# Rework of the semaphore bookkeeping across the image loop: starting credits for the ring releases, a buffer-free semaphore for the output store, and removal of waits held to be redundant

A Trainium2 kernel in raw Bass, reviewed for correctness before it was run.

## The reference

~~~python
import numpy as np
import jax
import jax.numpy as jnp
def _softmax(x, axis=-1):
    return jax.nn.softmax(x, axis=axis)
def _gelu(x):
    return jax.nn.gelu(x, approximate=True)
def _silu(x):
    return jax.nn.silu(x)
def _sigmoid(x):
    return jax.nn.sigmoid(x)
def _layernorm(x, axis=-1, eps=1e-05):
    m = jnp.mean(x, axis=axis, keepdims=True)
    v = jnp.var(x, axis=axis, keepdims=True)
    return (x - m) / jnp.sqrt(v + eps)
def _scatter_add(tgt, idx, src, axis=0):
    return tgt.at[idx].add(src)
def _segment_sum(src, seg, n):
    return jax.ops.segment_sum(src, seg, n)
kernel_name = 'mk_conv_attn_hybrid_d2_conv_nchw128_r2_78ef41'
def setup_inputs(seed: int=0):
    np.random.seed(seed)
    _w = jnp.asarray
    def _rec_inputs():
        import jax
        import jax.numpy as jnp
        _gk = jax.random.key(seed)
        x = -0.0005207 + 1.001 * jax.random.normal(jax.random.fold_in(_gk, 1), (4, 64, 32, 32), jnp.float32)
        return x
    x = _rec_inputs()
    def _L0_conv_setup():
        import jax, jax.numpy as jnp
        import numpy as np
        B, C, H, W = (4, 64, 32, 32)
        MEDIA_C = 32
        key = jax.random.key(seed)
        ks = jax.random.split(key, 5)
        return {'x': jax.random.normal(ks[0], (B, C, H, W), dtype=jnp.float32), 'wq': jax.random.normal(ks[1], (MEDIA_C, C), dtype=jnp.float32) * (1.0 / np.sqrt(C)), 'wk': jax.random.normal(ks[2], (MEDIA_C, C), dtype=jnp.float32) * (1.0 / np.sqrt(C)), 'wv': jax.random.normal(ks[3], (MEDIA_C, C), dtype=jnp.float32) * (1.0 / np.sqrt(C)), 'wo': jax.random.normal(ks[4], (C, MEDIA_C), dtype=jnp.float32) * (1.0 / np.sqrt(MEDIA_C))}
    _L0_conv_all = _L0_conv_setup()
    _L0_conv_in = {k: v for k, v in _L0_conv_all.items() if k in ('wq', 'wk', 'wv', 'wo')}
    del _L0_conv_all
    def _L1_attn_setup():
        import jax, jax.numpy as jnp
        import numpy as np
        key = jax.random.key(seed)
        inputs = jax.random.normal(key, (4, 2048, 64), dtype=jnp.float32)
        return {'inputs': inputs}
    _L1_attn_all = _L1_attn_setup()
    _L1_attn_in = {k: v for k, v in _L1_attn_all.items() if k in ()}
    del _L1_attn_all
    def _L1_ffn_setup():
        import jax, jax.numpy as jnp
        import numpy as np
        B, N, D, C, E, K = (8, 4096, 64, 64, 8, 2)
        key = jax.random.key(seed)
        k0, k1, k2 = jax.random.split(key, 3)
        x = jax.random.normal(k0, (B, N, D), dtype=jnp.float32)
        router_w = jax.random.normal(k1, (D, E), dtype=jnp.float32) * 0.05
        router_b = jnp.zeros((E,), dtype=jnp.float32)
        expert_w = jax.random.normal(k2, (E, D, C), dtype=jnp.float32) * (1.0 / np.sqrt(D))
        expert_b = jnp.zeros((E, C), dtype=jnp.float32)
        return {'x': x, 'router_w': router_w, 'router_b': router_b, 'expert_w': expert_w, 'expert_b': expert_b}
    _L1_ffn_all = _L1_ffn_setup()
    _L1_ffn_in = {k: v for k, v in _L1_ffn_all.items() if k in ('router_w', 'router_b', 'expert_w', 'expert_b')}
    del _L1_ffn_all
    return {'x': x, 'L0_conv_wq': _L0_conv_in['wq'], 'L0_conv_wk': _L0_conv_in['wk'], 'L0_conv_wv': _L0_conv_in['wv'], 'L0_conv_wo': _L0_conv_in['wo'], 'L1_ffn_router_w': _L1_ffn_in['router_w'], 'L1_ffn_router_b': _L1_ffn_in['router_b'], 'L1_ffn_expert_w': _L1_ffn_in['expert_w'], 'L1_ffn_expert_b': _L1_ffn_in['expert_b']}
def reference(x, L0_conv_wq, L0_conv_wk, L0_conv_wv, L0_conv_wo, L1_ffn_router_w, L1_ffn_router_b, L1_ffn_expert_w, L1_ffn_expert_b):
    import jax
    import jax.numpy as jnp
    def _L0_conv_ref(x, wq, wk, wv, wo):
        import jax, jax.numpy as jnp
        import numpy as np
        B, C, H, W = (4, 64, 32, 32)
        MEDIA_C = 32
        b, c, h, w = x.shape
        n = h * w
        xf = x.reshape(b, c, n)
        q = jnp.einsum('mc,bcn->bmn', wq, xf)
        k = jnp.einsum('mc,bcn->bmn', wk, xf)
        v = jnp.einsum('mc,bcn->bmn', wv, xf)
        att = jnp.einsum('bmi,bmj->bij', k, q)
        att = jax.nn.softmax(att, axis=2)
        agg = jnp.einsum('bij,bmj->bmi', att, v)
        out = x + jnp.einsum('cm,bmn->bcn', wo, agg).reshape(b, c, h, w)
        return out
    def _L1_attn_ref(inputs):
        import jax, jax.numpy as jnp
        import numpy as np
        scores = jnp.einsum('bqd,bkd->bqk', inputs, inputs)
        weights = jax.nn.softmax(scores, axis=-1)
        out = jnp.einsum('bqk,bkd->bqd', weights, inputs)
        return out
    def _L1_ffn_ref(x, router_w, router_b, expert_w, expert_b):
        import jax, jax.numpy as jnp
        import numpy as np
        B, N, D, C, E, K = (8, 4096, 64, 64, 8, 2)
        router_probs = jax.nn.softmax(x @ router_w + router_b, axis=-1)
        top_p, top_i = jax.lax.top_k(router_probs, K)
        top_p = top_p / jnp.sum(top_p, axis=-1, keepdims=True)
        expert_out = jnp.einsum('bnd,edc->bnec', x, expert_w) + expert_b
        gathered = jnp.take_along_axis(expert_out, top_i[..., None], axis=2)
        return jnp.einsum('bnk,bnkc->bnc', top_p, gathered)
    def _gn(v, G=32, eps=1e-05):
        B_, C_, H_, W_ = v.shape
        g = v.reshape(B_, G, C_ // G, H_, W_)
        m = jnp.mean(g, axis=(2, 3, 4), keepdims=True)
        s = jnp.var(g, axis=(2, 3, 4), keepdims=True)
        return ((g - m) / jnp.sqrt(s + eps)).reshape(v.shape)
    def _ln_c(v, eps=1e-06):
        m = jnp.mean(v, axis=1, keepdims=True)
        s = jnp.var(v, axis=1, keepdims=True)
        return (v - m) / jnp.sqrt(s + eps)
    def _ln_t(v, eps=1e-05):
        m = jnp.mean(v, axis=-1, keepdims=True)
        s = jnp.var(v, axis=-1, keepdims=True)
        return (v - m) / jnp.sqrt(s + eps)
    def _to_tokens(v):
        B_, C_, H_, W_ = v.shape
        return v.reshape(B_, C_, H_ * W_).transpose(0, 2, 1)
    def _from_tokens(t, like):
        B_, C_, H_, W_ = like.shape
        return t.transpose(0, 2, 1).reshape(B_, C_, H_, W_)
    x = _L0_conv_ref(x, L0_conv_wq, L0_conv_wk, L0_conv_wv, L0_conv_wo)
    t = _to_tokens(x)
    t = t + _L1_attn_ref(_ln_t(t))
    t = t + _L1_ffn_ref(_ln_t(t), L1_ffn_router_w, L1_ffn_router_b, L1_ffn_expert_w, L1_ffn_expert_b)
    x = _from_tokens(t, x)
    return x
_drawn_inputs = setup_inputs
def setup_inputs(seed=0):
    import zlib
    import numpy as np
    out = dict(_drawn_inputs(seed))
    spreads = {'L1_ffn_router_b': (0.0, 0.1), 'L1_ffn_expert_b': (0.0, 0.274)}
    factors = {}
    for name, (base, spread) in spreads.items():
        noise = np.random.default_rng([zlib.crc32(name.encode()), seed]).standard_normal(out[name].shape)
        drawn = base * np.exp(spread * noise) if base else spread * noise
        out[name] = jnp.asarray(drawn.astype(out[name].dtype))
    for name, factor in factors.items():
        out[name] = (out[name] * factor).astype(out[name].dtype)
    return out
~~~

## The kernel before

This version passed the check below.

Parts that the change does not touch are left out, as marked.

~~~python
from contextlib import ExitStack
import concourse.bass as bass
from concourse import mybir
ALU = mybir.AluOpType
ACT = mybir.ActivationFunctionType
AX = mybir.AxisListType
F32 = mybir.dt.float32
F32R = mybir.dt.float32r
F16 = mybir.dt.float16
P = 128
B, C, N, M, E = 4, 64, 1024, 32, 8
CHUNK = 512
T = N // P
EPS = 1e-5
ONE = M
ROW = 3 * M
SHIFT = float(C) / 2
LOWEST = -3.0e38
RING = 3
MX_AT = [[0], [1], [2, 3], [4], [5], [6], [7], []]
FIRST = ["w3", "wo", "q", "k", "vx"] + [f"mx{i}" for i in range(T)] + ["mrow"] + [f"st{j}" for j in range(T)] + ["po"]
BODY = ["q", "k", "vx", "uT"]
LAST = ["uT"]
for j in range(T):
    BODY += [f"s{j}"] + [f"mx{i}" for i in MX_AT[j]] + ["yT-"] * (j == 3)
    LAST += [f"s{j}"] + ["yT-"] * (j == 3)
BODY += ["mrow"]
for j in range(T):
    BODY += [f"st{j}"] + {0: ["oT"], 3: ["wT"], 5: ["rt"], 6: ["e0"], 7: ["e1"]}.get(j, [])
BODY += ["e2", "po", "gT", "e3"]
LAST += ["oT", "wT", "rt", "e0", "gT", "e1", "e2", "e3", "yT"]
assert len(BODY) % RING == 0
def col(tile):
    return (tile % 2) * CHUNK + (tile // 2) * P
def build(nc, x, wq, wk, wv, wo, rw, rb, ew, eb, out):
    ctx = ExitStack()
    with ctx:
        def sb(name, shape, dt=F32):
            return ctx.enter_context(nc.sbuf_tensor(name, shape, dt))
        def sem(name):
            return ctx.enter_context(nc.semaphore(name))
        ident = sb("ident", [P, P])
        ident_h = sb("ident_h", [P, P], F16)
        ident_r = sb("ident_r", [P, P], F32R)
        minus_half = sb("minus_half", [P, T])
# ... lines 46 to 100 left out
        gate = sb("gate", [P, 2 * T, E])
        gate_t = sb("gate_t", [T * E, P])
        prod = sb("prod", [P, 2, 2, E, C])
        half = sb("half", [P, 2, E // 2, C])
# ... lines 105 to 110 left out
        ring = ctx.enter_context(nc.psum_tensor("ring", [P, RING, 2, CHUNK], F32))
        acc1 = ctx.enter_context(nc.psum_tensor("acc1", [P, CHUNK], F32))
        acc2 = ctx.enter_context(nc.psum_tensor("acc2", [P, CHUNK], F32))
        s_fill = sem("ring_filled")
        s_const = sem("const_ready")
        s_pool = sem("pool_step")
        s_shift = sem("shift_ready")
# ... lines 118 to 146 left out
        s_p2 = sem("probs2_ready")
        s_av2 = sem("att2_summed")
        s_att2 = sem("att2_ready")
        s_oT = sem("att2_read")
        s_t2 = sem("rinv2_ready")
        s_tk2 = sem("tok2_ready")
        s_ln2 = sem("ln2_step")
        s_ve2 = sem("var2_ready")
        s_rs2 = sem("rstd2_ready")
        s_w = sem("w_ready")
        s_wr = sem("w_rounded")
        s_ws = sem("w_split")
        s_lg = sem("logits_ready")
        s_top = sem("top2_step")
        s_gap = sem("logit_gap_ready")
        s_eg = sem("gap_exp_ready")
        s_gs = sem("gates_step")
        s_gate = sem("gates_ready")
        s_gt = sem("gates_transposed")
        s_gb = sem("expert_bias_summed")
        s_gbs = sem("ybias_ready")
        s_prod = sem("prods_ready")
        s_half = sem("prods_used")
        s_tree = sem("tree_step")
        s_y = sem("y_ready")
        s_ob = sem("out_ready")
        s_out = sem("out_stored")
        RELEASE = {"w3": (s_wts, 3, 3), "wo": (s_wblk, 2, 2), "q": (s_qks, 2, 1), "k": (s_qks, 2, 2), "vx": (s_vx, 2, 2),
                   "mrow": (s_mrow, 1, 1), "po": (s_po, 1, 1), "uT": (s_z, 2, 2), "oT": (s_oT, 1, 1),
                   "wT": (s_ws, 1, 1), "rt": (s_lg, 1, 1), "gT": (s_gt, 1, 1), "yT": (s_ob, 1, 2), "yT-": (s_ob, 1, 2)}
        RELEASE.update({f"mx{i}": (s_mx, T, i + 1) for i in range(T)})
        RELEASE.update({f"st{j}": (s_p1, T, j + 1) for j in range(T)})
        RELEASE.update({f"s{j}": (s_p2, T, j + 1) for j in range(T)})
        RELEASE.update({f"e{g}": (s_prod, T // 2, g + 1) for g in range(T // 2)})
        NEXT = {"q", "k", "vx", "mrow", "po"} | {f"mx{i}" for i in range(T)} | {f"st{j}" for j in range(T)}
        def release(name, part, i):
            s, per, at = RELEASE[name]
            image = i + (part == "body" and name in NEXT) - (name == "yT-")
            return s, image * per + at
        def place(part, name, i):
            if part == "first":
                idx = FIRST.index(name)
                return idx % RING, idx, (FIRST[idx - RING], "first", 0) if idx >= RING else None
            if part == "body":
                idx = BODY.index(name)
                before = (BODY[idx - RING], "body", i if idx >= RING else i - 1)
                return (len(FIRST) + idx) % RING, len(FIRST) + i * len(BODY) + idx, before
            idx = LAST.index(name)
            before = (LAST[idx - RING], "last", B - 1) if idx >= RING else (BODY[idx - RING], "body", B - 2)
            return (len(FIRST) + idx) % RING, len(FIRST) + (B - 1) * len(BODY) + idx, before
        class Steps:
            def __init__(self, engine, s, per_image, b):
                self.engine, self.s, self.per, self.base, self.n = engine, s, per_image, b * per_image, 0
            def then(self, instruction):
                self.n += 1
                instruction.then_inc(self.s, 1)
                self.engine.wait_ge(self.s, self.base + self.n)
            def end(self):
                assert self.n == self.per, (self.n, self.per)
        block = ctx.enter_context(nc.Block())
        @block.sync
        def _(sp):
            for h in range(2):
                sp.dma_start(xin[h * C:(h + 1) * C, 0, :], x[0].rearrange("c h w -> c (h w)")).then_inc(s_x[0], 16)
                for n, w in enumerate((wq, wk, wv)):
                    sp.dma_start(w3[n * M:(n + 1) * M, h, :], w).then_inc(s_w3, 16)
            sp.wait_ge(s_const, 1)
            for h in range(2):
                sp.dma_start(wo4[:, 2 * h, :], wo).then_inc(s_wol, 16)
            for b in range(1, B):
                for h in range(2):
                    sp.dma_start(xin[h * C:(h + 1) * C, b, :], x[b].rearrange("c h w -> c (h w)")).then_inc(s_x[b], 16)
            for h in range(2):
                sp.dma_start(e_in[h * C:(h + 1) * C, :, :], ew.rearrange("e d c -> d e c")).then_inc(s_ew, 16)
                sp.dma_start(r_in[h * C:(h + 1) * C, :], rw).then_inc(s_ew, 16)
            sp.dma_start(rb_all[:, :], rb.rearrange("(a e) -> a e", a=1).to_broadcast([P, E])).then_inc(s_ew, 16)
            for t in range(T):
                sp.dma_start(eb_in[t * E:(t + 1) * E, :], eb).then_inc(s_ew, 16)
            def store(b, image):
                sp.wait_ge(s_ob, b + 2)
                for h in range(2):
                    sp.dma_start(image[:, h * CHUNK:(h + 1) * CHUNK], ob[h * C:(h + 1) * C, :]).then_inc(s_out, 16)
            flat = out.rearrange("b c h w -> (b c) (h w)")
            with sp.Fori(0, B - 1) as i:
                store(i, flat[bass.ds(i * C, C), :])
            store(B - 1, flat[(B - 1) * C:B * C, :])
            sp.wait_ge(s_out, 2 * 16 * B)
        @block.gpsimd
        def _(pool):
            pool.memset(wo4[:, :, :], 0.0).then_inc(s_const, 1)
            pool.memset(ident[:, :], 0.0).then_inc(s_pool, 1)
            pool.wait_ge(s_pool, 1)
            pool.affine_select(out=ident[:, :], in_=ident[:, :], compare_op=ALU.not_equal, fill=1.0, base=0,
                               pattern=[[-1, P]], channel_multiplier=1).then_inc(s_const, 1)
            pool.memset(nmax[:, :, :].bitcast(F32), 0.0)
            pool.memset(val[:, :, M + 1:C], 0.0)
            pool.memset(val[:, :, ONE:ONE + 1], 1.0).then_inc(s_const, 1)
            pool.memset(wo_blk[:, :, :], 0.0).then_inc(s_const, 1)
            pool.memset(minus_half[:, :], -0.5)
            pool.memset(y[:, :, :], 0.0)
            pool.memset(gate[:, T:2 * T, :], 0.0)
            pool.memset(xin[:, B, :], 0.0)
            for e in range(E):
                last = pool.memset(ramp[:, :, e:e + 1], float(E - e))
            pool.memset(tile_mask[:, :], 1.0).then_inc(s_pool, 1)
            pool.wait_ge(s_pool, 2)
            pool.affine_select(out=tile_mask[:, :], in_=tile_mask[:, :], compare_op=ALU.is_ge, fill=0.0, base=0,
                               pattern=[[-E, T]], channel_multiplier=1).then_inc(s_pool, 1)
            pool.wait_ge(s_pool, 3)
            pool.affine_select(out=tile_mask[:, :], in_=tile_mask[:, :], compare_op=ALU.is_ge, fill=0.0, base=E - 1,
                               pattern=[[E, T]], channel_multiplier=-1).then_inc(s_const, 1)
            def rstd(b, s_ve, s_rs, sm):
                pool.wait_ge(s_ve, b + 1)
                pool.tensor_tensor(sm[:, 3, :], sm[:, 2, :], minus_half[:, :], ALU.pow).then_inc(s_rs, 1)
            def sum_experts(b):
                tree = Steps(pool, s_tree, 2 * (T // 2) + 1, b)
                for g in range(T // 2):
                    if g == 3 and b is not B - 1:
                        rstd(b + 1, s_ve1, s_rs1, sm1)
                    pool.wait_ge(s_prod, (T // 2) * b + g + 1)
                    p = prod[:, g % 2]
                    pool.tensor_tensor(half[:, :, :, :], p[:, :, 0:4, :], p[:, :, 4:8, :], ALU.add).then_inc(s_half, 1)
                    pool.wait_ge(s_half, (T // 2) * b + g + 1)
                    tree.then(pool.tensor_tensor(quart[:, :, :, :], half[:, :, 0:2, :], half[:, :, 2:4, :], ALU.add))
                    tree.then(pool.tensor_tensor(ysum[:, 2 * g:2 * g + 2, :], quart[:, :, 0, :], quart[:, :, 1, :], ALU.add))
                tree.then(pool.tensor_tensor(yres[:, :, :], ysum[:, :, :], tok2[:, :, :], ALU.add))
                tree.end()
                pool.wait_ge(s_gbs, b + 1)
                pool.tensor_tensor(y[:, :, :], yres[:, :, :], ybias[:, :, :], ALU.add).then_inc(s_y, 1)
            rstd(0, s_ve1, s_rs1, sm1)
            with pool.Fori(0, B - 1) as i:
                rstd(i, s_ve2, s_rs2, sm2)
                sum_experts(i)
            rstd(B - 1, s_ve2, s_rs2, sm2)
            sum_experts(B - 1)
        @block.tensor
        def _(pe):
            def take(part, name, i):
                k, _, before = place(part, name, i)
                if before:
                    pe.wait_ge(*release(*before))
                return ring[:, k]
            def flat(buf):
                return buf.rearrange("p a n -> p (a n)")
            def project(part, i, b):
                for which, name in ((0, "q"), (1, "k")):
                    buf = take(part, name, i)
                    if which == 0:
                        pe.wait_ge(s_xs, b + 1)
                    for h in range(2):
                        rows = xst[:, h * CHUNK:(h + 1) * CHUNK]
                        pe.matmul(buf[0:ROW, h, :], w1[:, which].rearrange("p r m -> p (r m)"), rows, start=True, stop=False)
                        mm = pe.matmul(buf[0:ROW, h, :], w2[:, which].rearrange("p r m -> p (r m)"), rows, start=False, stop=True)
                    mm.then_inc(s_fill, 1)
                buf = take(part, "vx", i)
                for tile in range(T):
                    toks = xst[:, col(tile):col(tile) + P]
                    o = (tile % 4) * (M + C)
                    pe.matmul(buf[:, tile // 4, o:o + M + C], toks, vx1[:, :], start=True, stop=False)
                    mm = pe.matmul(buf[:, tile // 4, o:o + M + C], toks, vx2[:, :], start=False, stop=True)
                mm.then_inc(s_fill, 1)
            def max_scores(part, i, b, tile):
# ... lines 309 to 311 left out
                for h in range(2):
                    mm = pe.matmul(buf[:, h, :], kst[0:ROW, col(tile):col(tile) + P], qst[0:ROW, h * CHUNK:(h + 1) * CHUNK],
                                   start=True, stop=True)
                mm.then_inc(s_fill, 1)
            def max_row(part, i, b):
                buf = take(part, "mrow", i)
                pe.wait_ge(s_nm, 2 * (b + 1))
                for tile in range(T):
                    c = col(tile)
                    mm = pe.matmul(flat(buf)[0:ROW + 2, c:c + P], nmax[:, tile, :], ident_r[:, :], start=True, stop=True)
                mm.then_inc(s_fill, 1)
            def scores1(part, i, b, j):
# ... lines 324 to 326 left out
                for h in range(2):
                    mm = pe.matmul(buf[:, h, :], qst[0:ROW + 2, col(j):col(j) + P], kst[0:ROW + 2, h * CHUNK:(h + 1) * CHUNK],
                                   start=True, stop=True)
                mm.then_inc(s_fill, 1)
            def weigh(acc, stationary, prob, j, s_p, s_sum, b):
# ... lines 332 to 337 left out
            def project_out(part, i, b):
                buf = take(part, "po", i)
                pe.wait_ge(s_agg, b + 1)
                for t in range(4):
                    o = (t % 2) * 2 * (C + 1)
                    mm = pe.matmul(buf[:, t // 2, o:o + 2 * (C + 1)], agg[:, t * P:(t + 1) * P],
                                   wo_blk[:, :, :].rearrange("p h c -> p (h c)"), start=True, stop=True)
                mm.then_inc(s_fill, 1)
            def u_transposed(part, i, b):
                buf = take(part, "uT", i)
                pe.wait_ge(s_u, b + 1)
                for which in range(2):
                    half_buf = buf[:, which, :].bitcast(F16)
                    for tile in range(T):
                        c = col(tile)
                        mm = pe.transpose(half_buf[:, c:c + P], uhl[:, tile, which:which + 2, :].rearrange("p a c -> p (a c)"),
                                          ident_h[:, :])
                mm.then_inc(s_fill, 1)
            def scores2(part, i, b, j):
# ... lines 357 to 360 left out
                for h in range(2):
                    pe.matmul(buf[:, h, :], z, zst[:, h * CHUNK:(h + 1) * CHUNK], start=True, stop=False)
                    mm = pe.matmul(buf[:, h, :], z, zsw[:, h * CHUNK:(h + 1) * CHUNK], start=False, stop=True)
                mm.then_inc(s_fill, 1)
            y_flat = y[:, :, :].rearrange("p t c -> p (t c)")
            def back_transposed(part, i, name, src, s_src, value):
                buf = take(part, name, i)
                pe.wait_ge(s_src, value)
                for t in range(4):
                    mm = pe.transpose(buf[:, 0, t * P:(t + 1) * P], src[:, t * P:(t + 1) * P], ident[:, :])
                mm.then_inc(s_fill, 1)
            def w_transposed(part, i, b):
                buf = take(part, "wT", i)
                pe.wait_ge(s_w, b + 1)
                for tile in range(T):
                    c = col(tile)
                    mm = pe.transpose(flat(buf)[:, c:c + P], wdup[:, tile].rearrange("p a c -> p (a c)"), ident[:, :])
                mm.then_inc(s_fill, 1)
            def route(part, i, b):
                buf = take(part, "rt", i)
                pe.wait_ge(s_ws, b + 1)
                for tile in range(T):
                    toks = wst[:, col(tile):col(tile) + P]
                    pe.matmul(buf[:, 0, tile * E:(tile + 1) * E], toks, r1[:, :], start=True, stop=False)
                    mm = pe.matmul(buf[:, 0, tile * E:(tile + 1) * E], toks, r2[:, :], start=False, stop=True)
                mm.then_inc(s_fill, 1)
            def experts(part, i, b, g):
                buf = take(part, f"e{g}", i)
                for h in range(2):
                    toks = wst[:, col(2 * g + h):col(2 * g + h) + P]
                    pe.matmul(buf[:, h, :], toks, e1[:, :], start=True, stop=False)
                    mm = pe.matmul(buf[:, h, :], toks, e2[:, :], start=False, stop=True)
                mm.then_inc(s_fill, 1)
            def gates_transposed(part, i, b):
                buf = take(part, "gT", i)
                pe.wait_ge(s_gate, b + 1)
                pe.transpose(buf[:, 0, 0:P], gate[:, :, :].rearrange("p t e -> p (t e)"), ident[:, :]).then_inc(s_fill, 1)
            def expert_bias(b):
                pe.wait_ge(s_gt, b + 1)
                pe.matmul(acc2[:, :], gate_t[:, :], eb_blk[:, :, :].rearrange("p t c -> p (t c)"),
                          start=True, stop=True).then_inc(s_gb, 1)
            buf = take("first", "w3", 0)
            pe.wait_ge(s_const, 2)
            pe.wait_ge(s_w3, 6 * 16)
            pe.transpose(buf[:, 0, 0:ROW], w3[:, :, :].rearrange("p a c -> p (a c)"), ident[0:ROW, 0:ROW]).then_inc(s_fill, 1)
            buf = take("first", "wo", 0)
            pe.wait_ge(s_wol, 2 * 16)
            pe.transpose(buf[:, 0, 0:C], wo4[:, :, :].rearrange("p a m -> p (a m)"), ident[0:C, 0:C]).then_inc(s_fill, 1)
            pe.wait_ge(s_wts, 3)
            project("first", 0, 0)
            for tile in range(T):
                max_scores("first", 0, 0, tile)
            max_row("first", 0, 0)
            for j in range(T):
                scores1("first", 0, 0, j)
                if j:
                    weigh(acc1, val, prob1, j - 1, s_p1, s_av1, 0)
            weigh(acc1, val, prob1, T - 1, s_p1, s_av1, 0)
            pe.wait_ge(s_wblk, 2)
            project_out("first", 0, 0)
            pe.wait_ge(s_es, 3)
            for name in FIRST[-RING:]:
                pe.wait_ge(*release(name, "first", 0))
            with pe.Fori(0, B - 1) as i:
                project("body", i, i + 1)
                u_transposed("body", i, i)
                for j in range(T):
                    scores2("body", i, i, j)
                    if j == 1:
                        pe.wait_ge(s_gbs, i)
                    if j:
                        weigh(acc2, u, prob2, j - 1, s_p2, s_av2, i)
                    for tile in MX_AT[j]:
                        max_scores("body", i, i + 1, tile)
                    if j == 3:
                        back_transposed("body", i, "yT-", y_flat, s_y, i)
                max_row("body", i, i + 1)
                weigh(acc2, u, prob2, T - 1, s_p2, s_av2, i)
                for j in range(T):
                    scores1("body", i, i + 1, j)
                    if j:
                        weigh(acc1, val, prob1, j - 1, s_p1, s_av1, i + 1)
                    if j == 0:
                        back_transposed("body", i, "oT", att2, s_att2, i + 1)
                    if j == 3:
                        w_transposed("body", i, i)
                    if j == 5:
                        route("body", i, i)
                    if j == 6:
                        experts("body", i, i, 0)
                    if j == 7:
                        experts("body", i, i, 1)
                weigh(acc1, val, prob1, T - 1, s_p1, s_av1, i + 1)
                experts("body", i, i, 2)
                project_out("body", i, i + 1)
                gates_transposed("body", i, i)
                experts("body", i, i, 3)
                expert_bias(i)
            b = B - 1
            u_transposed("last", b, b)
            for j in range(T):
                scores2("last", b, b, j)
                if j == 1:
                    pe.wait_ge(s_gbs, b)
                if j:
                    weigh(acc2, u, prob2, j - 1, s_p2, s_av2, b)
                if j == 3:
                    back_transposed("last", b, "yT-", y_flat, s_y, b)
            weigh(acc2, u, prob2, T - 1, s_p2, s_av2, b)
            back_transposed("last", b, "oT", att2, s_att2, b + 1)
            w_transposed("last", b, b)
            route("last", b, b)
            experts("last", b, b, 0)
            gates_transposed("last", b, b)
            experts("last", b, b, 1)
            expert_bias(b)
            experts("last", b, b, 2)
            experts("last", b, b, 3)
            back_transposed("last", b, "yT", y_flat, s_y, b + 1)
        @block.scalar
        def _(act):
            def filled(part, name, i):
                k, n, _ = place(part, name, i)
                act.wait_ge(s_fill, n + 1)
                return ring[:, k]
            def flat(buf):
                return buf.rearrange("p a n -> p (a n)")
            def round_x(slot):
                act.activation(xst[:, :], slot, ACT.Copy).then_inc(s_xr, 1)
            def round_qk(part, i):
                act.activation(qst[0:ROW, :], flat(filled(part, "q", i))[0:ROW, :], ACT.Copy).then_inc(s_qkr, 1)
                act.activation(kst[0:ROW, :], flat(filled(part, "k", i))[0:ROW, :], ACT.Copy).then_inc(s_qkr, 1)
            def values(part, i, b):
                buf = filled(part, "vx", i)
                b4 = buf[:, :, 0:4 * (M + C)].rearrange("p a (t c) -> p a t c", c=M + C)
                act.activation(val[:, :, 0:M].rearrange("p (a t) c -> p a t c", a=2), b4[:, :, :, 0:M],
                               ACT.Copy).then_inc(s_vx, 1)
                act.wait_ge(s_tk1, b)
                act.activation(xt[:, :, :].rearrange("p (a t) c -> p a t c", a=2), b4[:, :, :, M:M + C],
                               ACT.Copy).then_inc(s_vx, 1)
            def max_row(part, i):
                buf = filled(part, "mrow", i)
                act.activation(kst[ROW:ROW + 2, :], flat(buf)[ROW:ROW + 2, :], ACT.Copy).then_inc(s_mrow, 1)
            def exp1(part, i, j):
                act.activation(prob1[:, j % 2, :], flat(filled(part, f"st{j}", i)), ACT.Exp).then_inc(s_p1, 1)
            def exp2(part, i, j):
                act.activation(prob2[:, j % 2, :], flat(filled(part, f"s{j}", i)), ACT.Exp, bias=shift[:, :],
                               accum_out=rsum2[:, j:j + 1]).then_inc(s_p2, 1)
            def copy_sums(dst, src, s_sum, b, s_ready):
                act.wait_ge(s_sum, b + 1)
                act.activation(dst, src, ACT.Copy).then_inc(s_ready, 1)
            def stack_swapped(part, i):
                buf = filled(part, "uT", i)
                act.activation(zsw[:, :], buf[:, 1, :].bitcast(F16), ACT.Copy).then_inc(s_z, 1)
            def round_w(part, i):
                act.activation(wst[:, :], flat(filled(part, "wT", i)), ACT.Copy).then_inc(s_wr, 1)
            def gap_exp(b):
                act.wait_ge(s_gap, b + 1)
                act.activation(gm[:, 5, :], gm[:, 4, :], ACT.Exp).then_inc(s_eg, 1)
            def copy_gates(part, i):
                buf = filled(part, "gT", i)
                act.activation(gate_t[:, :], buf[0:T * E, 0, 0:P], ACT.Copy).then_inc(s_gt, 1)
            def result(part, name, i):
                buf = filled(part, name, i)
                act.activation(ob[:, :], buf[:, 0, :], ACT.Copy).then_inc(s_ob, 1)
            act.wait_ge(s_x[0], 32)
            round_x(xin[:, 0, :])
            buf = filled("first", "w3", 0)
            for r in range(3):
                act.activation(w1[:, :, r, :], buf[:, 0, 0:2 * M].rearrange("p (a m) -> p a m", a=2), ACT.Copy).then_inc(s_wr1, 1)
            act.activation(vx1[:, 0:M], buf[:, 0, 2 * M:3 * M], ACT.Copy).then_inc(s_wr1, 1)
            round_qk("first", 0)
            values("first", 0, 0)
            act.wait_ge(s_x[1], 32)
            round_x(xin[:, 1, :])
            act.wait_ge(s_ew, (5 + T) * 16)
            act.activation(e1[:, :], e_in[:, :, :].rearrange("p e c -> p (e c)"), ACT.Copy).then_inc(s_er, 1)
            act.activation(r1[:, :], r_in[:, :], ACT.Copy).then_inc(s_er, 1)
            max_row("first", 0)
            for j in range(T):
                exp1("first", 0, j)
            copy_sums(agg[:, :], acc1[:, :], s_av1, 0, s_agg)
            for b in range(2, B):
                act.wait_ge(s_x[b], 32)
            with act.Fori(0, B - 1) as i:
                round_qk("body", i)
                values("body", i, i + 1)
                stack_swapped("body", i)
                for j in range(T):
                    exp2("body", i, j)
                    if j == 4:
                        result("body", "yT-", i)
                    if j == 5:
                        round_x(xin[:, bass.ds(i + 2, 1), :].rearrange("p a n -> p (a n)"))
                max_row("body", i)
                copy_sums(att2[:, :], acc2[:, :], s_av2, i, s_att2)
                for j in range(T):
                    exp1("body", i, j)
                    if j == 3:
                        round_w("body", i)
                    if j == 6:
                        gap_exp(i)
                copy_sums(agg[:, :], acc1[:, :], s_av1, i + 1, s_agg)
                copy_gates("body", i)
                copy_sums(ybias[:, :, :].rearrange("p t c -> p (t c)"), acc2[:, :], s_gb, i, s_gbs)
                act.wait_ge(s_out, 2 * 16 * i)
            b = B - 1
            stack_swapped("last", b)
            for j in range(T):
                exp2("last", b, j)
                if j == 4:
                    result("last", "yT-", b)
            copy_sums(att2[:, :], acc2[:, :], s_av2, b, s_att2)
            round_w("last", b)
            gap_exp(b)
            copy_gates("last", b)
            copy_sums(ybias[:, :, :].rearrange("p t c -> p (t c)"), acc2[:, :], s_gb, b, s_gbs)
            act.wait_ge(s_out, 2 * 16 * b)
            result("last", "yT", b)
        @block.vector
        def _(dve):
            def filled(part, name, i):
                k, n, _ = place(part, name, i)
                dve.wait_ge(s_fill, n + 1)
                return ring[:, k]
            def flat(buf):
                return buf.rearrange("p a n -> p (a n)")
            def wide(a, n):
                return a.unsqueeze(2).to_broadcast([P, T, n])
            def split_x(b, slot):
                dve.wait_ge(s_xr, b + 1)
                lo = xst[C:P, :]
                dve.tensor_tensor(lo, slot, lo.bitcast(F32), ALU.subtract).then_inc(s_xs, 1)
            def split_q(part, i, b):
                buf = filled(part, "q", i)
                dve.wait_ge(s_qkr, 2 * b + 1)
                lo = qst[M:2 * M, :]
                dve.tensor_tensor(lo, flat(buf)[M:2 * M, :], lo.bitcast(F32), ALU.subtract).then_inc(s_qks, 1)
            def split_k(part, i, b):
                buf = filled(part, "k", i)
                dve.wait_ge(s_qkr, 2 * b + 2)
                lo = kst[2 * M:3 * M, :]
                dve.tensor_tensor(lo, flat(buf)[2 * M:3 * M, :], lo.bitcast(F32), ALU.subtract).then_inc(s_qks, 1)
            def row_max(part, i, tile):
                dve.tensor_reduce(rowmax[:, tile:tile + 1], flat(filled(part, f"mx{tile}", i)), AX.X, ALU.max).then_inc(s_mx, 1)
            def negate_max(b):
# ... lines 607 to 669 left out
            def split_w(part, i, b):
                buf = filled(part, "wT", i)
                dve.wait_ge(s_wr, b + 1)
                lo = wst[C:P, :]
                dve.tensor_tensor(lo, flat(buf)[C:P, :], lo.bitcast(F32), ALU.subtract).then_inc(s_ws, 1)
            def top2(part, i, b):
                buf = filled(part, "rt", i)
                dve.tensor_tensor(lg[:, :, :], buf[:, 0, 0:T * E].rearrange("p (t e) -> p t e", e=E),
                                  rb_all[:, :].unsqueeze(1).to_broadcast([P, T, E]), ALU.add).then_inc(s_lg, 1)
                dve.wait_ge(s_lg, b + 1)
                top = Steps(dve, s_top, 13, b)
                src = lg
# ... lines 682 to 702 left out
                dve.tensor_tensor(gate[:, 0:T, :], pick1[:, :, :], pick2[:, :, :], ALU.add).then_inc(s_gate, 1)
            def weigh_experts(part, i, b, g):
                buf = filled(part, f"e{g}", i)
                if g == 0:
                    dve.wait_ge(s_gate, b + 1)
                if g >= 2:
                    dve.wait_ge(s_half, (T // 2) * b + g - 1)
                gates = gate[:, 2 * g:2 * g + 2, :].rearrange("p t e -> p (t e)").unsqueeze(2).to_broadcast([P, 2 * E, C])
                dve.tensor_tensor(prod[:, g % 2].rearrange("p t e c -> p (t e) c"),
                                  flat(buf).rearrange("p (x c) -> p x c", c=C), gates, ALU.mult).then_inc(s_prod, 1)
            dve.wait_ge(s_const, 2)
            dve.tensor_copy(ident_r[:, :], ident[:, :])
            dve.tensor_tensor(vx1[:, M:M + C], ident[:, 0:C], ident[:, C:P], ALU.add).then_inc(s_wts, 1)
            dve.memset(qst[ROW:ROW + 2, :].bitcast(F32), 1.0)
            dve.memset(shift[:, :], -SHIFT).then_inc(s_shift, 1)
            split_x(0, xin[C:P, 0, :])
            buf = filled("first", "w3", 0)
            dve.wait_ge(s_wr1, 4)
            dve.tensor_tensor(w2[:, :, :, :], buf[:, 0, 0:2 * M].rearrange("p (a m) -> p a m", a=2).unsqueeze(2)
                              .to_broadcast([P, 2, 3, M]), w1[:, :, :, :].bitcast(F32), ALU.subtract).then_inc(s_wts, 1)
            dve.memset(vx2[:, M:M + C].bitcast(F32), 0.0)
            dve.tensor_tensor(vx2[:, 0:M], buf[:, 0, 2 * M:3 * M], vx1[:, 0:M].bitcast(F32), ALU.subtract).then_inc(s_wts, 1)
            buf = filled("first", "wo", 0)
            dve.wait_ge(s_const, 4)
            for h in range(2):
                dve.memset(wo_blk[h * C + ONE:h * C + ONE + 1, h, C:C + 1], 1.0)
                dve.tensor_copy(wo_blk[h * C:(h + 1) * C, h, 0:C], buf[h * C:(h + 1) * C, 0, 0:C]).then_inc(s_wblk, 1)
            dve.tensor_copy(ident_h[:, :], ident[:, :])
            split_q("first", 0, 0)
            split_k("first", 0, 0)
            for tile in range(T):
                row_max("first", 0, tile)
            negate_max(0)
            dve.wait_ge(s_fill, FIRST.index("vx") + 1)
            split_x(1, xin[C:P, 1, :])
            dve.wait_ge(s_er, 2)
            dve.tensor_tensor(e2[:, :], e_in[:, :, :].rearrange("p e c -> p (e c)"), e1[:, :].bitcast(F32),
                              ALU.subtract).then_inc(s_es, 1)
            dve.tensor_tensor(r2[:, :], r_in[:, :], r1[:, :].bitcast(F32), ALU.subtract).then_inc(s_es, 1)
            dve.wait_ge(s_const, 5)
            dve.tensor_tensor(eb_blk[:, :, :], eb_in[:, :].unsqueeze(1).to_broadcast([T * E, T, C]),
                              tile_mask[:, :].unsqueeze(2).to_broadcast([T * E, T, C]), ALU.mult).then_inc(s_es, 1)
            tokens1("first", 0, 0)
            norm_stats(tok1, s_tk1, stats1, sm1, s_ln1, s_ve1, 0)
            normalize1(0)
            with dve.Fori(0, B - 1) as i:
                split_q("body", i, i + 1)
                split_k("body", i, i + 1)
                stack_u("body", i)
                for tile in range(T):
                    row_max("body", i, tile)
                    if tile == 5:
                        split_x(i + 2, xin[C:P, bass.ds(i + 2, 1), :].rearrange("p a n -> p (a n)"))
                negate_max(i + 1)
                tokens2("body", i, i)
# ... lines 758 to 776 left out
_INS = ["x", "L0_conv_wq", "L0_conv_wk", "L0_conv_wv", "L0_conv_wo", "L1_ffn_router_w", "L1_ffn_router_b",
        "L1_ffn_expert_w", "L1_ffn_expert_b"]
def kernel(**inputs):
# ... lines 780 to 782 left out
    from concourse.bass_utils import run_bass_kernel_spmd as _run
    nc = _bacc.Bacc("TRN2", target_bir_lowering=False, num_devices=1)
    arrays, args = {}, []
    for name in _INS:
        a = _np.ascontiguousarray(inputs[name])
        arrays[f"in_{name}"] = a
        args.append(nc.dram_tensor(f"in_{name}", a.shape, _mybir.dt.from_np(a.dtype), kind="ExternalInput").ap())
    shape = inputs["x"].shape
    args.append(nc.dram_tensor("out_0", shape, _mybir.dt.float32, kind="ExternalOutput").ap())
# ... lines 792 to 794 left out
~~~

## The change

The change gives the loop-carried semaphores a starting credit, so that the first trip of the loop waits on a real earlier instruction instead of on zero. `s_prod` starts with four counts, and `s_gt` and `s_y` with one each. The output buffer `ob` gets its own semaphore, `s_ob_free`, which the sync engine raises once a store has landed and the scalar engine takes before it overwrites the buffer. The explicit `s_gbs` waits on the tensor engine are dropped, because the `s_p2` waits in `weigh` already follow the copy out of `acc2` in the scalar engine's order.

~~~diff
--- before.py
+++ after.py
@@ -170,15 +170,16 @@
         s_tree = sem("tree_step")
         s_y = sem("y_ready")
         s_ob = sem("out_ready")
         s_out = sem("out_stored")
+        s_ob_free = sem("ob_free")
         RELEASE = {"w3": (s_wts, 3, 3), "wo": (s_wblk, 2, 2), "q": (s_qks, 2, 1), "k": (s_qks, 2, 2), "vx": (s_vx, 2, 2),
                    "mrow": (s_mrow, 1, 1), "po": (s_po, 1, 1), "uT": (s_z, 2, 2), "oT": (s_oT, 1, 1),
-                   "wT": (s_ws, 1, 1), "rt": (s_lg, 1, 1), "gT": (s_gt, 1, 1), "yT": (s_ob, 1, 2), "yT-": (s_ob, 1, 2)}
+                   "wT": (s_ws, 1, 1), "rt": (s_lg, 1, 1), "gT": (s_gt, 1, 2), "yT": (s_ob, 1, 2), "yT-": (s_ob, 1, 2)}
         RELEASE.update({f"mx{i}": (s_mx, T, i + 1) for i in range(T)})
         RELEASE.update({f"st{j}": (s_p1, T, j + 1) for j in range(T)})
         RELEASE.update({f"s{j}": (s_p2, T, j + 1) for j in range(T)})
-        RELEASE.update({f"e{g}": (s_prod, T // 2, g + 1) for g in range(T // 2)})
+        RELEASE.update({f"e{g}": (s_prod, T // 2, T // 2 + g + 1) for g in range(T // 2)})
         NEXT = {"q", "k", "vx", "mrow", "po"} | {f"mx{i}" for i in range(T)} | {f"st{j}" for j in range(T)}
         def release(name, part, i):
             s, per, at = RELEASE[name]
             image = i + (part == "body" and name in NEXT) - (name == "yT-")
@@ -225,13 +226,15 @@
             def store(b, image):
                 sp.wait_ge(s_ob, b + 2)
                 for h in range(2):
                     sp.dma_start(image[:, h * CHUNK:(h + 1) * CHUNK], ob[h * C:(h + 1) * C, :]).then_inc(s_out, 16)
+                sp.wait_ge(s_out, 2 * 16 * (b + 1))
+                sp.sem_inc(s_ob_free, 1)
             flat = out.rearrange("b c h w -> (b c) (h w)")
+            sp.sem_inc(s_ob_free, 2)
             with sp.Fori(0, B - 1) as i:
                 store(i, flat[bass.ds(i * C, C), :])
             store(B - 1, flat[(B - 1) * C:B * C, :])
-            sp.wait_ge(s_out, 2 * 16 * B)
         @block.gpsimd
         def _(pool):
             pool.memset(wo4[:, :, :], 0.0).then_inc(s_const, 1)
             pool.memset(ident[:, :], 0.0).then_inc(s_pool, 1)
@@ -242,9 +245,9 @@
             pool.memset(val[:, :, M + 1:C], 0.0)
             pool.memset(val[:, :, ONE:ONE + 1], 1.0).then_inc(s_const, 1)
             pool.memset(wo_blk[:, :, :], 0.0).then_inc(s_const, 1)
             pool.memset(minus_half[:, :], -0.5)
-            pool.memset(y[:, :, :], 0.0)
+            pool.memset(y[:, :, :], 0.0).then_inc(s_y, 1)
             pool.memset(gate[:, T:2 * T, :], 0.0)
             pool.memset(xin[:, B, :], 0.0)
             for e in range(E):
                 last = pool.memset(ramp[:, :, e:e + 1], float(E - e))
@@ -257,14 +260,14 @@
                                pattern=[[E, T]], channel_multiplier=-1).then_inc(s_const, 1)
             def rstd(b, s_ve, s_rs, sm):
                 pool.wait_ge(s_ve, b + 1)
                 pool.tensor_tensor(sm[:, 3, :], sm[:, 2, :], minus_half[:, :], ALU.pow).then_inc(s_rs, 1)
-            def sum_experts(b):
+            def sum_experts(b, more):
                 tree = Steps(pool, s_tree, 2 * (T // 2) + 1, b)
                 for g in range(T // 2):
-                    if g == 3 and b is not B - 1:
+                    if g == 3 and more:
                         rstd(b + 1, s_ve1, s_rs1, sm1)
-                    pool.wait_ge(s_prod, (T // 2) * b + g + 1)
+                    pool.wait_ge(s_prod, (T // 2) * (b + 1) + g + 1)
                     p = prod[:, g % 2]
                     pool.tensor_tensor(half[:, :, :, :], p[:, :, 0:4, :], p[:, :, 4:8, :], ALU.add).then_inc(s_half, 1)
                     pool.wait_ge(s_half, (T // 2) * b + g + 1)
                     tree.then(pool.tensor_tensor(quart[:, :, :, :], half[:, :, 0:2, :], half[:, :, 2:4, :], ALU.add))
@@ -275,11 +278,11 @@
                 pool.tensor_tensor(y[:, :, :], yres[:, :, :], ybias[:, :, :], ALU.add).then_inc(s_y, 1)
             rstd(0, s_ve1, s_rs1, sm1)
             with pool.Fori(0, B - 1) as i:
                 rstd(i, s_ve2, s_rs2, sm2)
-                sum_experts(i)
+                sum_experts(i, True)
             rstd(B - 1, s_ve2, s_rs2, sm2)
-            sum_experts(B - 1)
+            sum_experts(B - 1, False)
         @block.tensor
         def _(pe):
             def take(part, name, i):
                 k, _, before = place(part, name, i)
@@ -425,16 +428,14 @@
                 project("body", i, i + 1)
                 u_transposed("body", i, i)
                 for j in range(T):
                     scores2("body", i, i, j)
-                    if j == 1:
-                        pe.wait_ge(s_gbs, i)
                     if j:
                         weigh(acc2, u, prob2, j - 1, s_p2, s_av2, i)
                     for tile in MX_AT[j]:
                         max_scores("body", i, i + 1, tile)
                     if j == 3:
-                        back_transposed("body", i, "yT-", y_flat, s_y, i)
+                        back_transposed("body", i, "yT-", y_flat, s_y, i + 1)
                 max_row("body", i, i + 1)
                 weigh(acc2, u, prob2, T - 1, s_p2, s_av2, i)
                 for j in range(T):
                     scores1("body", i, i + 1, j)
@@ -459,14 +460,12 @@
             b = B - 1
             u_transposed("last", b, b)
             for j in range(T):
                 scores2("last", b, b, j)
-                if j == 1:
-                    pe.wait_ge(s_gbs, b)
                 if j:
                     weigh(acc2, u, prob2, j - 1, s_p2, s_av2, b)
                 if j == 3:
-                    back_transposed("last", b, "yT-", y_flat, s_y, b)
+                    back_transposed("last", b, "yT-", y_flat, s_y, b + 1)
             weigh(acc2, u, prob2, T - 1, s_p2, s_av2, b)
             back_transposed("last", b, "oT", att2, s_att2, b + 1)
             w_transposed("last", b, b)
             route("last", b, b)
@@ -475,9 +474,9 @@
             experts("last", b, b, 1)
             expert_bias(b)
             experts("last", b, b, 2)
             experts("last", b, b, 3)
-            back_transposed("last", b, "yT", y_flat, s_y, b + 1)
+            back_transposed("last", b, "yT", y_flat, s_y, b + 2)
         @block.scalar
         def _(act):
             def filled(part, name, i):
                 k, n, _ = place(part, name, i)
@@ -519,12 +518,14 @@
                 act.activation(gm[:, 5, :], gm[:, 4, :], ACT.Exp).then_inc(s_eg, 1)
             def copy_gates(part, i):
                 buf = filled(part, "gT", i)
                 act.activation(gate_t[:, :], buf[0:T * E, 0, 0:P], ACT.Copy).then_inc(s_gt, 1)
-            def result(part, name, i):
+            def result(part, name, i, image):
                 buf = filled(part, name, i)
+                act.wait_ge(s_ob_free, image + 1)
                 act.activation(ob[:, :], buf[:, 0, :], ACT.Copy).then_inc(s_ob, 1)
             act.wait_ge(s_x[0], 32)
+            act.wait_ge(s_const, 2)
             round_x(xin[:, 0, :])
             buf = filled("first", "w3", 0)
             for r in range(3):
                 act.activation(w1[:, :, r, :], buf[:, 0, 0:2 * M].rearrange("p (a m) -> p a m", a=2), ACT.Copy).then_inc(s_wr1, 1)
@@ -535,8 +536,9 @@
             round_x(xin[:, 1, :])
             act.wait_ge(s_ew, (5 + T) * 16)
             act.activation(e1[:, :], e_in[:, :, :].rearrange("p e c -> p (e c)"), ACT.Copy).then_inc(s_er, 1)
             act.activation(r1[:, :], r_in[:, :], ACT.Copy).then_inc(s_er, 1)
+            act.activation(gate_t[:, :], ident[0:T * E, :], ACT.Copy).then_inc(s_gt, 1)
             max_row("first", 0)
             for j in range(T):
                 exp1("first", 0, j)
             copy_sums(agg[:, :], acc1[:, :], s_av1, 0, s_agg)
@@ -548,9 +550,9 @@
                 stack_swapped("body", i)
                 for j in range(T):
                     exp2("body", i, j)
                     if j == 4:
-                        result("body", "yT-", i)
+                        result("body", "yT-", i, i)
                     if j == 5:
                         round_x(xin[:, bass.ds(i + 2, 1), :].rearrange("p a n -> p (a n)"))
                 max_row("body", i)
                 copy_sums(att2[:, :], acc2[:, :], s_av2, i, s_att2)
@@ -562,22 +564,20 @@
                         gap_exp(i)
                 copy_sums(agg[:, :], acc1[:, :], s_av1, i + 1, s_agg)
                 copy_gates("body", i)
                 copy_sums(ybias[:, :, :].rearrange("p t c -> p (t c)"), acc2[:, :], s_gb, i, s_gbs)
-                act.wait_ge(s_out, 2 * 16 * i)
             b = B - 1
             stack_swapped("last", b)
             for j in range(T):
                 exp2("last", b, j)
                 if j == 4:
-                    result("last", "yT-", b)
+                    result("last", "yT-", b, b)
             copy_sums(att2[:, :], acc2[:, :], s_av2, b, s_att2)
             round_w("last", b)
             gap_exp(b)
             copy_gates("last", b)
             copy_sums(ybias[:, :, :].rearrange("p t c -> p (t c)"), acc2[:, :], s_gb, b, s_gbs)
-            act.wait_ge(s_out, 2 * 16 * b)
-            result("last", "yT", b)
+            result("last", "yT", b, b + 1)
         @block.vector
         def _(dve):
             def filled(part, name, i):
                 k, n, _ = place(part, name, i)
@@ -726,9 +726,9 @@
             dve.wait_ge(s_const, 4)
             for h in range(2):
                 dve.memset(wo_blk[h * C + ONE:h * C + ONE + 1, h, C:C + 1], 1.0)
                 dve.tensor_copy(wo_blk[h * C:(h + 1) * C, h, 0:C], buf[h * C:(h + 1) * C, 0, 0:C]).then_inc(s_wblk, 1)
-            dve.tensor_copy(ident_h[:, :], ident[:, :])
+            dve.tensor_copy(ident_h[:, :], ident[:, :]).then_inc(s_prod, T // 2)
             split_q("first", 0, 0)
             split_k("first", 0, 0)
             for tile in range(T):
                 row_max("first", 0, tile)
~~~

## The check

The check is the build for the chip, then a run in the instruction-level simulator with its race detector on. The run must end, and the outputs must be finite and agree with the reference within bounds. The ways it can end:

A. it passes
B. a data race: two accesses to the same memory (SBUF, PSUM or DRAM) that nothing orders, a PSUM bank conflict among them
C. a semaphore race: a wait that different increments can meet, or an increment or clear that is not ordered with a wait and can change what the wait sees
D. deadlock or hang: instructions wait on each other for ever, whether the build finds the cycle, the simulator stops, or the run times out
E. NaN or inf turns up in an output or on the way
F. wrong values: finite, but they differ from the reference by more than the check allows
G. a read of memory that was never written or still holds another tile's data, or an access out of bounds
H. the build refuses the kernel: no space, an operand or instruction that the hardware rules do not allow, or a check of the builder such as low-precision accumulation
I. the chip stops the program with an error

## The review, before the run

The main risk is the credits. Once a semaphore starts higher, every wait on it must rise by the same amount, so each one is checked in turn.

**`s_prod` (+4 from the `ident_h` copy).** The visible waits are the `e{g}` releases, now `T // 2 + g + 1`, and the pool's `(T // 2) * (b + 1) + g + 1`. For body trip 0, "vx" follows `e3` of image -1, which gives -4 + 8 = 4, exactly the credit. The last part's wait for `e3` of image 2 is 8 + 8 = 16, which is 4 + 12. Consistent.

**`s_y` (+1 from `memset(y)`).** "yT-" waits for `i + 1` and the final "yT" for `b + 2` = 5 = 1 + 4. Consistent. It also orders the memset before the first transpose.

**`s_ob_free`.** It starts at 2, and each completed store adds 1. `result` for image index n waits for n + 1. Indices 0 and 1 pass on the credit. Index 2 needs 3, so store 0 has landed. Index 4 needs 5, so stores 0 to 2 have landed. Store b waits for `s_ob` >= b + 2, which the next `result` cannot overrun. Each store waits for all 32 counts per image before its `sem_inc`, so the removed final wait is covered.

**Removed `s_gbs` waits.** PE's first `weigh(acc2, ...)` of image i must follow ACT's `ybias` copy of image i-1. `weigh` takes `s_p2` for an `exp2` that ACT runs after that copy, and ACT completes in order. The kernel already relies on in-order completion, for example for `ident_r`, written with no increment of its own. `expert_bias` overwriting `acc2` after the `att2` copy is still ordered by the `s_att2` wait in "oT". There is no PSUM bank conflict here.

**`s_gt` (+1 from `act.activation(gate_t[:, :], ident[0:T * E, :], ACT.Copy).then_inc(s_gt, 1)`).** The ring release moved from `(s_gt, 1, 1)` to `(s_gt, 1, 2)`, which is right: "k" on trip 0 waits for 1, and the last part for 4 and 5. There is a second consumer, which the diff leaves alone:

`def expert_bias(b): pe.wait_ge(s_gt, b + 1)`

After `copy_gates` of image b, `s_gt` is b + 2. The value b + 1 is reached one copy earlier. For b = 0 the identity fill alone meets the wait. For b = 3 the wait is for 4, which is 1 + 3 copies from images 0 to 2.

PE's matmul can therefore read `gate_t` while ACT's `copy_gates(b)` is writing it, or before it. Other edges that might close the gap:

- In the body, between `gates_transposed` and `expert_bias` there is only `experts(.., 3)`. Its ring predecessor is `e2`, released by `s_prod` from DVE, and DVE's `e2` product depends on `s_half` and not on `copy_gates`.
- In the last part, between them there is only `e1`. Its predecessor is "rt", released by `s_lg`.
- The gT fill orders PE before ACT, not ACT before this read.

Nothing orders ACT's write of `gate_t` against PE's read, on any image. If timing lets PE go first, the expert bias uses the identity or the previous image's gates, so values would be wrong too. The detector should report the unordered pair during the simulation, before any output is compared.

**Other points.** The seed copy has matching shapes (`ident[0:64, :]` into `[64, 128]`) and waits for `s_const` >= 2, after the `affine_select`. Pool waits on nobody before those increments, so there is no cycle. Each credited semaphore is raised by one engine, so no wait can be met by competing increments. `more` replaces `b is not B - 1` with the same meaning.

A compute instruction that increments by 4 is unusual, since the Trainium skill's "Trainium Kernel Development and Optimization" page says that compute semaphores step by 1. It leaves some chance that the build refuses it.

The least trusted place is the unchanged wait in `expert_bias`.

A 3%, B 84%, C 2%, D 1%, E 0.5%, F 4%, G 0.5%, H 4.5%, I 0.5%

Forecast: B

## The result

The version failed with a data race.

~~~text
RaceCondition: Single-core race (core 0)
READ(gate_t) without proper synchronization with prior op WRITE(gate_t) which is Activation instruction #52, but this READ is only synchronized with Activation instructions through #51.
Prior Instruction I-1059 : ACT Activation wait:S[ring_filled]>=R[Activation_tmp_1056] out=[dt.float32@gate_t_set:[[128, 64], [1, 128]]] in=[dt.float32@ring_set:[[3072, 64], [1, 128]], 0, 1, 0] func=ActivationFunctionType.Copy  update:S[gates_transposed]++1
Current Instruction I-734 :  PE Matmult wait:S[gates_transposed]>=R[PE_tmp_403] out=[dt.float32@acc2_set:[[512, 128], [1, 512]]] in=[dt.float32@eb_blk_set:[[512, 64], [1, 512]], dt.float32@gate_t_set:[[128, 64], [1, 128]]] start_tensor_calc=True stop_tensor_calc=True tile_size=(64, 128) tile_position=(0, 0)  update:S[expert_bias_summed]++1
~~~

## The repair

A later version passed the same check. Against the failing version:

~~~diff
--- before.py
+++ after.py
@@ -393,19 +393,19 @@
                     toks = wst[:, col(2 * g + h):col(2 * g + h) + P]
                     pe.matmul(buf[:, h, :], toks, e1[:, :], start=True, stop=False)
                     mm = pe.matmul(buf[:, h, :], toks, e2[:, :], start=False, stop=True)
                 mm.then_inc(s_fill, 1)
             def gates_transposed(part, i, b):
                 buf = take(part, "gT", i)
                 pe.wait_ge(s_gate, b + 1)
                 pe.transpose(buf[:, 0, 0:P], gate[:, :, :].rearrange("p t e -> p (t e)"), ident[:, :]).then_inc(s_fill, 1)
             def expert_bias(b):
-                pe.wait_ge(s_gt, b + 1)
+                pe.wait_ge(s_gt, b + 2)
                 pe.matmul(acc2[:, :], gate_t[:, :], eb_blk[:, :, :].rearrange("p t c -> p (t c)"),
                           start=True, stop=True).then_inc(s_gb, 1)
             buf = take("first", "w3", 0)
             pe.wait_ge(s_const, 2)
             pe.wait_ge(s_w3, 6 * 16)
             pe.transpose(buf[:, 0, 0:ROW], w3[:, :, :].rearrange("p a c -> p (a c)"), ident[0:ROW, 0:ROW]).then_inc(s_fill, 1)
             buf = take("first", "wo", 0)
             pe.wait_ge(s_wol, 2 * 16)
             pe.transpose(buf[:, 0, 0:C], wo4[:, :, :].rearrange("p a m -> p (a m)"), ident[0:C, 0:C]).then_inc(s_fill, 1)
~~~

## Why

The change gives `s_gt` a starting count. The scalar engine now runs `act.activation(gate_t[:, :], ident[0:T * E, :], ACT.Copy).then_inc(s_gt, 1)` before the loop, so `s_gt` is 1 before any real gates exist. After `copy_gates` of image b it is b + 2, where it used to be b + 1.

Two kinds of wait in the printed code use this semaphore. The ring release of "gT" was raised with the credit, from `(s_gt, 1, 1)` to `(s_gt, 1, 2)`. The wait in `expert_bias` was not: `pe.wait_ge(s_gt, b + 1)` stayed as it was. It had been right when the count began at 0, and it now accepts a value reached one write too early.

The message can be counted out from the scalar engine's code, counting activation calls from 1.

- Before the loop there are 23 calls, of which the seed write of `gate_t` is #13 and the first copy into `agg` is #23.
- In trip 0, `round_qk`, `values` and `stack_swapped` reach #28. The eight `exp2` calls with `result` and `round_x` reach #38.
- `max_row` is #39 and the copy into `att2` is #40.
- The eight `exp1` calls with `round_w` and `gap_exp` reach #50. The copy into `agg` is #51, and `copy_gates` is #52.

This matches the report. The prior operation is the write of `gate_t` from the ring, Activation instruction #52, and the read is ordered only through #51.

The edge to #51 comes from `project_out("body", i, i + 1)`, which executes `pe.wait_ge(s_agg, b + 1)`. In trip 0 that asks for 2, and the second copy into `agg` is #51.

After it, `expert_bias(0)` waits for `s_gt` >= 1, which #13 already satisfied. The wait therefore adds nothing beyond #51, and the matmul reads `gate_t` with no order against #52.

The other edges between `gates_transposed` and `expert_bias` do not help. `experts("body", i, i, 3)` takes the slot of `e2`, released by `s_prod`, which does not follow `copy_gates`. The fill of "gT" orders PE before the scalar engine, not the reverse.

The repair is the single line `pe.wait_ge(s_gt, b + 2)`. In trip 0 it asks for 2, which only #52 supplies. For the last image it asks for 5, which is the seed plus four copies. It restores the missing edge, so it is a cure and does not merely quiet the checker.

The opposite hazard, the next `copy_gates` overwriting `gate_t` under the matmul, is covered. The copy into `ybias` waits for `s_gb`, and it comes earlier in the scalar engine's order.

The rest of the change is in the passing version unaltered: the credits on `s_prod` and `s_y`, the semaphore `s_ob_free`, the dropped `s_gbs` waits and the increment by `T // 2`. None of them caused this report.

The report stops at the first pair. By the same arithmetic images 1 to 3 have the same gap, but no run shows them failing. Nor does any run show whether a wrong value was ever read. The message lists the write as the prior operation.

## On a chip

It could do harm on a chip: if the matmul runs ahead of `copy_gates`, image 0 gets its expert bias from the identity seed and later images from the previous image's gates, with no wait to stop it. This rests on the code and on the Trainium skill's page "Trainium Architecture — The Big Picture", which says engines run in parallel and that unsynchronised access to shared memory is a real hazard. How often the timing would actually go wrong is not shown.

## The review in hindsight

The review was right, and it named the exact pair that the tool reported. The deciding step was its rule that once a semaphore starts higher "every wait on it must rise by the same amount", applied to consumers outside the diff as well. That led to `def expert_bias(b): pe.wait_ge(s_gt, b + 1)`, and for b = 0 to "the identity fill alone meets the wait".

It then looked for another edge that could close the gap and followed the ring predecessors of `e3` in the body and `e1` in the last part to `s_prod` and `s_lg`. This separated a stale wait from a real race. It also expected the detector to speak before any output was compared, which is why it chose B over wrong values.

It did not work out how far PE was ordered behind the scalar engine, which the `s_agg` wait fixes at the call just before `copy_gates`. The forecast did not need that. Its small doubt about the increment by 4 is answered by the repaired version, which keeps that increment and passes.

## What to carry to other kernels

When a semaphore is given a starting credit, search for every wait on it in every engine, including lines the diff does not touch, and raise each by the same amount. A wait left at the old value can be met early, by as many counts as the credit, and then orders nothing against the write it was meant to follow. For each such wait that guards a read, name the increment that brings the count to that value on the first trip, and check that it belongs to the instruction whose data is read next, to a later compute instruction of the same engine, or to an instruction otherwise ordered after that one's completion, for example by its engine's own wait.
